# A change to a kernel

A Trainium2 kernel in Tile for eight cores. Each change is traced through the code before it is run; then its result is given, and at the end why.

## The inputs

From the reference program:

~~~python
kernel_name = 'mk_adj_ffn_d1_adj_512_3b07e3'
def setup_float32(seed: int = 0):
    np.random.seed(seed)
    _w = jnp.asarray
    def _rec_inputs():
        import jax
        import jax.numpy as jnp
        _gk = jax.random.key(0)
        x = -0.0005207 + 1.001 * jax.random.normal(jax.random.fold_in(_gk, 1), (4096, 512), jnp.float32)
        _w = (1.0 + jnp.arange(4096, dtype=jnp.float32)) ** -0.5
        _w = _w / _w.mean()
        _pij = jnp.clip(0.00390625 * _w[:, None] * _w[None, :], 0.0, 1.0)
        _a = jax.random.uniform(jax.random.fold_in(_gk, 2), (4096, 4096)) < _pij
        _af = _a.astype(jnp.float32)
        adj = _af
        return x, adj
    x, adj = _rec_inputs()
    def _L0_gnn_setup():
        import jax, jax.numpy as jnp
        import numpy as np
        N = 4096
        INPUT_DIM = 512
        KEY_DIM = 64
        OUT_DIM = 512
        N_HEADS = 8
        IDENTITY_BIAS = 0.01
        MASK_VAL = 1e+16
        def _xavier(key, shape, gain=np.sqrt(2.0)):
            std = gain * np.sqrt(2.0 / (shape[-2] + shape[-1]))
            return jax.random.normal(key, shape, dtype=jnp.float32) * np.float32(std)
        key = jax.random.key(0)
        kx, ka, kk, kq, kv, ko = jax.random.split(key, 6)
        node_matrix = jax.random.normal(kx, (N, INPUT_DIM), dtype=jnp.float32)
        adjacency_matrix = jax.random.bernoulli(ka, 0.01, (N, N)).astype(jnp.float32)
        Wks = _xavier(kk, (N_HEADS, INPUT_DIM, KEY_DIM))
        Wqs = _xavier(kq, (N_HEADS, INPUT_DIM, KEY_DIM))
        Wvs = _xavier(kv, (N_HEADS, INPUT_DIM, KEY_DIM))
        Wo = _xavier(ko, (N_HEADS, KEY_DIM, OUT_DIM))
        return {'node_matrix': node_matrix, 'adjacency_matrix': adjacency_matrix, 'Wks': Wks, 'Wqs': Wqs, 'Wvs': Wvs, 'Wo': Wo}
    _L0_gnn_all = _L0_gnn_setup()
    _L0_gnn_in = {k: v for k, v in _L0_gnn_all.items() if k in ('Wks', 'Wqs', 'Wvs', 'Wo', )}
    del _L0_gnn_all
    def _L0_ffn_setup():
        import jax, jax.numpy as jnp
        import numpy as np
        B, T, D = (4, 2048, 512)
        E, H, K = (8, 512, 2)
        key = jax.random.key(0)
        ks = jax.random.split(key, 8)
        s_in = 1.0 / np.sqrt(D)
        s_h = 1.0 / np.sqrt(H)
        return {'x': jax.random.normal(ks[0], (B, T, D), dtype=jnp.float32), 'Wg': jax.random.uniform(ks[1], (D, E), jnp.float32, -s_in, s_in), 'bg': jax.random.uniform(ks[2], (E,), jnp.float32, -s_in, s_in), 'W1': jax.random.uniform(ks[3], (E, D, H), jnp.float32, -s_in, s_in), 'b1': jax.random.uniform(ks[4], (E, H), jnp.float32, -s_in, s_in), 'W2': jax.random.uniform(ks[5], (E, H, H), jnp.float32, -s_h, s_h), 'b2': jax.random.uniform(ks[6], (E, H), jnp.float32, -s_h, s_h)}
    _L0_ffn_all = _L0_ffn_setup()
    _L0_ffn_in = {k: v for k, v in _L0_ffn_all.items() if k in ('Wg', 'bg', 'W1', 'b1', 'W2', 'b2', )}
    del _L0_ffn_all
    return {
        "x": x,
        "adj": adj,
        "L0_gnn_Wks": _L0_gnn_in["Wks"],
        "L0_gnn_Wqs": _L0_gnn_in["Wqs"],
        "L0_gnn_Wvs": _L0_gnn_in["Wvs"],
        "L0_gnn_Wo": _L0_gnn_in["Wo"],
        "L0_ffn_Wg": _L0_ffn_in["Wg"],
        "L0_ffn_bg": _L0_ffn_in["bg"],
        "L0_ffn_W1": _L0_ffn_in["W1"],
        "L0_ffn_b1": _L0_ffn_in["b1"],
        "L0_ffn_W2": _L0_ffn_in["W2"],
        "L0_ffn_b2": _L0_ffn_in["b2"],
    }
def setup_inputs():
    return {k: jnp.asarray(v).astype(jnp.bfloat16) for k, v in setup_float32(0).items()}
~~~

## The kernel

This version passes the check below.

~~~python
import math
import concourse.bass as bass
from concourse import mybir
BF = mybir.dt.bfloat16
F32 = mybir.dt.float32
AF = mybir.ActivationFunctionType
OP = mybir.AluOpType
AX = mybir.AxisListType
RANKS = ("core_a", "core_b", "hbm")
N, D, H, KD, E = 4096, 512, 8, 64, 8
NT = N // 8
P = 128
NC = NT // P
NP = H // 2
KT = D // P
VW = KD + 1
KVW = NT + NC * 2 * VW
LN_EPS = 1e-5
DIAG = math.exp(0.01)
EXP_SET = "natural_log_exp_and_others"
def input_shard_spec():
    return {"x": (RANKS, None), "adj": (RANKS, None)}
def kernel(tc, ins, outs):
    nc = tc.nc
    x, adj = ins["x"], ins["adj"]
    out = outs[0]
    groups = [list(range(8))]
    pid = nc.vector.partition_id()
    with (
        tc.tile_pool(name="const", bufs=1) as cst,
        tc.tile_pool(name="kv", bufs=1) as kvp,
        tc.tile_pool(name="adjn", bufs=1) as adjn,
        tc.tile_pool(name="adjt", bufs=2) as adjt,
        tc.tile_pool(name="pt", bufs=3) as ptp,
        tc.tile_pool(name="pm", bufs=4) as pmp,
        tc.tile_pool(name="wk", bufs=2) as wk,
        tc.tile_pool(name="wk1", bufs=1) as wk1,
        tc.tile_pool(name="dram", bufs=2, space=bass.MemoryType.DRAM) as drp,
        tc.tile_pool(name="sc", bufs=2, space=bass.MemoryType.PSUM) as scp,
        tc.tile_pool(name="pv", bufs=1, space=bass.MemoryType.PSUM) as pvp,
        tc.tile_pool(name="ms", bufs=2, space=bass.MemoryType.PSUM) as msp,
    ):
        nc.scalar.preload_act_table_set(EXP_SET)
        xs = cst.tile([P, NC, D], BF, name="xs")
        nc.sync.dma_start(out=xs[:], in_=x[:, :].rearrange("(t p) d -> p t d", p=P))
        wpool_cm = tc.tile_pool(name="wqkv", bufs=1)
        wp = wpool_cm.__enter__()
        wts = {}
        for nm in ("Wks", "Wqs", "Wvs"):
            w = wp.tile([P, KT, H, KD], BF, name=nm)
            src = ins["L0_gnn_" + nm]
            for k in range(KT):
                nc.sync.dma_start(
                    out=w[:, k], in_=src[:, k * P:(k + 1) * P, :].rearrange("h p c -> p h c")
                )
            wts[nm] = w
        adj_nat = []
        def load_adj(c):
            t = adjn.tile([P, N], BF, name="adj_nat")
            nc.sync.dma_start(out=t[:], in_=adj[c * P:(c + 1) * P, :])
            return t
        adj_nat.append(load_adj(0))
        ident = cst.tile([P, P], BF, name="ident")
        nc.vector.memset(ident[:], 1.0)
        nc.gpsimd.affine_select(
            out=ident[:], in_=ident[:], compare_op=OP.is_equal, fill=0.0, base=0,
            pattern=[[-1, P]], channel_multiplier=1,
        )
        eyeb = cst.tile([P, P], BF, name="eyeb")
        nc.vector.tensor_scalar_mul(eyeb[:], ident[:], DIAG)
        eps = cst.tile([P, 1], F32, name="eps")
        nc.vector.memset(eps[:], LN_EPS)
        sel = cst.tile([P, E, P], BF, name="sel")
        nc.vector.memset(sel[:], 1.0)
        nc.gpsimd.affine_select(
            out=sel[:], in_=sel[:], compare_op=OP.is_equal, fill=0.0, base=0,
            pattern=[[-1, E], [0, P]], channel_multiplier=1,
        )
        def layernorm(dst, src):
            st = wk.tile([P, 6], F32, name="ln_st")
            nc.vector.bn_stats(st[:], src)
            mv = wk.tile([P, 2], F32, name="ln_mv")
            nc.vector.bn_aggr(mv[:], st[:])
            lnv = wk.tile([P, 1], F32, name="ln_lv")
            nc.scalar.activation(lnv[:], mv[:, 1:2], AF.Ln, bias=eps[:])
            rstd = wk.tile([P, 1], F32, name="ln_rs")
            nc.scalar.activation(rstd[:], lnv[:], AF.Exp, scale=-0.5)
            nc.vector.tensor_scalar(dst, src, mv[:, 0:1], rstd[:], op0=OP.subtract, op1=OP.mult)
        xnT = wp.tile([P, KT, NT], BF, name="xnT")
        for t in range(NC):
            xn = wk.tile([P, D], BF, name="xn")
            layernorm(xn[:], xs[:, t, :])
            tp = scp.tile([P, KT, P], BF, name="sc")
            for k in range(KT):
                nc.tensor.transpose(tp[:, k, :], xn[:, k * P:(k + 1) * P], ident[:])
            nc.vector.tensor_copy(xnT[:, :, t * P:(t + 1) * P], tp[:])
        qT = cst.tile([P, NP, NT], BF, name="qT")
        kv_all = [kvp.tile([P, 8, KVW], BF, name=f"kv_all{p}") for p in range(NP)]
        kv_mine = [wp.tile([P, KVW], BF, name=f"kv_mine{p}") for p in range(NP)]
        for p in range(NP):
            nc.gpsimd.memset(kv_mine[p][:, NT:], 1.0)
        with tc.collective(
            replica_groups=groups, shared_outs=[t[:] for t in kv_all], sems=NP
        ) as cc:
            for p in range(NP):
                ps = scp.tile([P, NT], F32, name="sc")
                for k in range(KT):
                    nc.tensor.matmul(ps[:], wts["Wks"][:, k, 2 * p:2 * p + 2, :], xnT[:, k, :],
                                     start=k == 0, stop=k == KT - 1)
                nc.vector.tensor_copy(kv_mine[p][:, :NT], ps[:])
                ps = scp.tile([P, NC, 2, KD], F32, name="sc")
                for t in range(NC):
                    for k in range(KT):
                        nc.tensor.matmul(ps[:, t], xnT[:, k, t * P:(t + 1) * P],
                                         wts["Wvs"][:, k, 2 * p:2 * p + 2, :],
                                         start=k == 0, stop=k == KT - 1)
                nc.scalar.copy(
                    kv_mine[p][:, NT:].rearrange("p (t h v) -> p t h v", t=NC, h=2)[:, :, :, :KD],
                    ps[:],
                )
                cc.remote_dma_broadcast_einops(
                    kv_all[p][:], kv_mine[p][:], remote_sem=cc.sems[p], repeat="R p f -> S p R f"
                )
                ps = scp.tile([P, NT], F32, name="sc")
                for k in range(KT):
                    nc.tensor.matmul(ps[:], wts["Wqs"][:, k, 2 * p:2 * p + 2, :], xnT[:, k, :],
                                     start=k == 0, stop=k == KT - 1)
                nc.scalar.mul(qT[:, p, :], ps[:], KD ** -0.5)
            for p in range(NP):
                cc.wait_inc(cc.sems[p], 16, acquire=[kv_all[p][:]])
        def transpose_adj(c):
            an = adj_nat[c]
            off = pid * NT + c * P
            nc.vector.tensor_max(an[:, bass.ds(off, P)], an[:, bass.ds(off, P)], eyeb[:])
            at = adjt.tile([P, N // P, P], BF, name="adj_T")
            adj_T[c] = at
            for b in range(4):
                tp = msp.tile([P, 8, P], BF, name="ms")
                for j in range(8):
                    kt = b * 8 + j
                    nc.tensor.transpose(tp[:, j, :], an[:, kt * P:(kt + 1) * P], ident[:])
                nc.vector.tensor_copy(at[:, b * 8:(b + 1) * 8, :], tp[:])
                yield
        adj_T = [None] * NC
        for _ in transpose_adj(0):
            pass
        wpool_cm.__exit__(None, None, None)
        moe_cm = tc.tile_pool(name="moe", bufs=1, reuse_waits="tile")
        moe = moe_cm.__enter__()
        b1T = moe.tile([P, E, KT], BF, name="b1T")
        nc.sync.dma_start(out=b1T[:], in_=ins["L0_ffn_b1"][:, :].rearrange("e (m p) -> p e m", p=P))
        wg = moe.tile([P, KT, E], BF, name="wg")
        nc.sync.dma_start(out=wg[:], in_=ins["L0_ffn_Wg"][:, :].rearrange("(k p) e -> p k e", p=P))
        bg = moe.tile([P, E], BF, name="bg")
        nc.sync.dma_start(out=bg[:], in_=ins["L0_ffn_bg"][None, :].to_broadcast([P, E]))
        b2 = moe.tile([P, D], BF, name="b2")
        nc.vector.memset(b2[:], 0.0)
        nc.sync.dma_start(out=b2[:E, :], in_=ins["L0_ffn_b2"][:, :])
        wo = moe.tile([P, KT, D], BF, name="wo")
        nc.sync.dma_start(
            out=wo[:], in_=ins["L0_gnn_Wo"][:, :, :].rearrange("h k o -> (h k) o").rearrange(
                "(k p) o -> p k o", p=P)
        )
        adj_nat.append(load_adj(1))
        w1 = [moe.tile([P, KT, D], BF, name=f"w1_{e}") for e in range(E)]
        w2 = [moe.tile([P, KT, D], BF, name=f"w2_{e}") for e in range(E)]
        for e in range(E):
            nc.sync.dma_start(out=w1[e][:], in_=ins["L0_ffn_W1"][e].rearrange("(k p) o -> p k o", p=P))
        for e in range(E):
            nc.sync.dma_start(out=w2[e][:], in_=ins["L0_ffn_W2"][e].rearrange("(k p) o -> p k o", p=P))
        def attention(c, o_bf, fill):
            for p in range(NP):
                pv = [pvp.tile([P, 2 * VW], F32, name=f"pv{i}") for i in range(2)]
                kv = kv_all[p]
                for g in range(8):
                    s = scp.tile([P, 2, NT], F32, name="sc")
                    for j in range(NC):
                        for h in range(2):
                            nc.tensor.matmul(
                                s[:, h, j * P:(j + 1) * P],
                                kv[h * KD:(h + 1) * KD, g, j * P:(j + 1) * P],
                                qT[h * KD:(h + 1) * KD, p, c * P:(c + 1) * P],
                                start=True, stop=True,
                            )
                    pt = ptp.tile([P, 2, NT], BF, name="pt")
                    nc.scalar.activation(pt[:], s[:], AF.Exp)
                    pm = pmp.tile([P, 2, NT], BF, name="pm")
                    msk = adj_T[c][:, g * NC:(g + 1) * NC, :].rearrange("p a b -> p (a b)")
                    eng = nc.gpsimd if g % 4 == 1 else nc.vector
                    eng.tensor_tensor(pm[:], pt[:], msk[:, None, :].to_broadcast([P, 2, NT]),
                                      op=OP.mult)
                    for j in range(NC):
                        for h in range(2):
                            v0 = NT + (j * 2 + h) * VW
                            for f in range(2):
                                nc.tensor.matmul(
                                    pv[f][:, h * VW:(h + 1) * VW],
                                    pm[f * KD:(f + 1) * KD, h, j * P:(j + 1) * P],
                                    kv[f * KD:(f + 1) * KD, g, v0:v0 + VW],
                                    start=g == 0 and j == 0 and h == 0,
                                    stop=g == 7 and j == NC - 1 and h == 1,
                                    skip_group_check=True,
                                )
                    next(fill, None)
                oa = wk.tile([P, 2, VW], F32, name="oa")
                nc.vector.tensor_copy(oa[:], pv[0][:].rearrange("p (h v) -> p h v", h=2))
                ob = wk.tile([P, 2, VW], F32, name="ob")
                nc.vector.tensor_tensor(ob[:], oa[:], pv[1][:].rearrange("p (h v) -> p h v", h=2),
                                        op=OP.add)
                rc = wk.tile([P, 2, 1], F32, name="rc")
                nc.vector.reciprocal(rc[:], ob[:, :, KD:])
                for h in range(2):
                    nc.vector.tensor_scalar_mul(
                        o_bf[:, (2 * p + h) * KD:(2 * p + h + 1) * KD], ob[:, h, :KD], rc[:, h, :])
        def post(c, o_bf):
            last = c == NC - 1
            tp = msp.tile([P, KT, P], BF, name="ms")
            for k in range(KT):
                nc.tensor.transpose(tp[:, k, :], o_bf[:, k * P:(k + 1) * P], ident[:])
            oT = wk1.tile([P, KT, P], BF, name="oT")
            nc.vector.tensor_copy(oT[:], tp[:])
            yield
            ps = msp.tile([P, D], F32, name="ms")
            for k in range(KT):
                nc.tensor.matmul(ps[:], oT[:, k, :], wo[:, k, :], start=k == 0, stop=k == KT - 1)
            x1 = wk.tile([P, D], F32, name="x1")
            nc.vector.tensor_tensor(x1[:], ps[:], xs[:, c, :], op=OP.add)
            xn = wk1.tile([P, D], BF, name="xn2")
            layernorm(xn[:], x1[:])
            yield
            tp = msp.tile([P, KT, P], BF, name="ms")
            for k in range(KT):
                nc.tensor.transpose(tp[:, k, :], xn[:, k * P:(k + 1) * P], ident[:])
            xT = wk1.tile([P, KT, P], BF, name="xT2")
            nc.vector.tensor_copy(xT[:], tp[:])
            yield
            lg = msp.tile([P, E], F32, name="ms")
            for k in range(KT):
                nc.tensor.matmul(lg[:], xT[:, k, :], wg[:, k, :], start=k == 0, stop=k == KT - 1)
            lgs = wk1.tile([P, E], F32, name="lgs")
            nc.vector.tensor_tensor(lgs[:], lg[:], bg[:], op=OP.add)
            mx = wk1.tile([P, 8], F32, name="mx")
            nc.vector.max(mx[:], lgs[:])
            nm = wk1.tile([P, 1], F32, name="nm")
            nc.vector.tensor_scalar_mul(nm[:], mx[:, 0:1], -1.0)
            ge = wk1.tile([P, E], F32, name="ge")
            nc.scalar.activation(ge[:], lgs[:], AF.Exp, bias=nm[:])
            gm = wk1.tile([P, E], F32, name="gm")
            den = wk1.tile([P, 1], F32, name="den")
            nc.vector.scalar_tensor_tensor(gm[:], lgs[:], mx[:, 1:2], ge[:], op0=OP.is_ge,
                                           op1=OP.mult, accum_out=den[:])
            rd = wk1.tile([P, 1], F32, name="rd")
            nc.vector.reciprocal(rd[:], den[:])
            gp = wk1.tile([P, P], BF, name="gp")
            nc.gpsimd.memset(gp[:], 0.0)
            nc.vector.tensor_scalar_mul(gp[:, :E], gm[:], rd[:])
            gtp = msp.tile([P, P], BF, name="ms")
            nc.tensor.transpose(gtp[:], gp[:], ident[:])
            gT = wk1.tile([P, P], BF, name="gT")
            nc.vector.tensor_copy(gT[:], gtp[:])
            yield
            gbc = wk1.tile([P, E, P], BF, name="gbc")
            for b in range(2):
                gb = msp.tile([P, 4, P], F32, name="ms")
                for e in range(4):
                    nc.tensor.matmul(gb[:, e], sel[:, b * 4 + e, :], gT[:], start=True, stop=True)
                nc.vector.tensor_copy(gbc[:, b * 4:(b + 1) * 4, :], gb[:])
            yield
            hp = wk1.tile([P, E, KT, P], BF, name="hp")
            for e in range(E):
                ps = msp.tile([P, KT, P], F32, name="ms")
                for m in range(KT):
                    for k in range(KT):
                        nc.tensor.matmul(ps[:, m], w1[e][:, k, m * P:(m + 1) * P], xT[:, k, :],
                                         start=k == 0, stop=k == KT - 1)
                nc.vector.tensor_tensor(hp[:, e], ps[:],
                                        b1T[:, e, :, None].to_broadcast([P, KT, P]), op=OP.add)
                if last:
                    nc.scalar.activation(hp[:, e], hp[:, e], AF.Gelu)
                    nc.vector.tensor_tensor(hp[:, e], hp[:, e],
                                            gbc[:, e, None, :].to_broadcast([P, KT, P]), op=OP.mult)
                yield
            if not last:
                for b in range(2):
                    sl = slice(b * 4, (b + 1) * 4)
                    nc.scalar.activation(hp[:, sl], hp[:, sl], AF.Gelu)
                nc.scalar.preload_act_table_set(EXP_SET)
                for b in range(2):
                    sl = slice(b * 4, (b + 1) * 4)
                    nc.vector.tensor_tensor(hp[:, sl], hp[:, sl],
                                            gbc[:, sl, None, :].to_broadcast([P, 4, KT, P]), op=OP.mult)
            yield
            y = msp.tile([P, D], F32, name="ms")
            nc.tensor.matmul(y[:], gT[:], b2[:], start=True, stop=False)
            for e in range(E):
                for k in range(KT):
                    nc.tensor.matmul(y[:], hp[:, e, k, :], w2[e][:, k, :], start=False,
                                     stop=e == E - 1 and k == KT - 1)
                yield
            ot = wk1.tile([P, D], BF, name="ot")
            nc.vector.tensor_tensor(ot[:], y[:], x1[:], op=OP.add)
            oall = drp.tile([8, P, D], BF, name="oall")
            with tc.collective(replica_groups=groups, shared_outs=[oall[:]], sems=1) as cc:
                cc.remote_dma_broadcast_einops(oall[:], ot[:], remote_sem=cc.sems[0],
                                               repeat="R p f -> S R p f")
                cc.wait_inc(cc.sems[0], 16, acquire=[oall[:]])
            nc.sync.dma_start(
                out=out[:, :].rearrange("(r c p) d -> c r p d", r=8, c=NC)[c], in_=oall[:])
            yield
        def chain(*gens):
            for g_ in gens:
                yield from g_
        fill = chain(transpose_adj(1))
        for c in range(NC):
            if c >= 2:
                pass
            o_bf = wk.tile([P, D], BF, name="o_bf")
            attention(c, o_bf, fill)
            for _ in fill:
                pass
            if c + 2 < NC:
                adj_nat.append(load_adj(c + 2))
                fill = chain(post(c, o_bf), transpose_adj(c + 2))
            else:
                fill = post(c, o_bf)
        for _ in fill:
            pass
        moe_cm.__exit__(None, None, None)
~~~

## The check

Each version is built for the chip and then run in the instruction-level simulator with its race detector on. The run must end, and the outputs must be finite and agree with the reference within bounds. A version can fail by a data race, a semaphore race, a deadlock, NaN or inf, wrong values, a read of memory that it has not written, or a refusal by the build. The simulator fills memory that was never written with NaN and refuses most reads of bytes that still belong to an earlier tile. Tile gives a tile its slot at its first write; tiles of one tag take their slots in the order in which the code first writes them, while other ready work may be reordered; a deadlock over slots is found when the kernel is built. The race detector takes semaphore waits and drains, with what follows from them, as order. Queue order serves between TensorE's matmuls and transposes, except in the row-tile case below; on another engine it does not order a compute instruction's write after an earlier compute instruction's read, whatever the distance. It also counts as data races, when nothing orders them, two engines on one PSUM bank and 32-partition quadrant, reads included; two matmuls from different row tiles of one tiling mode into one bank and quadrant; and two Pool instructions in which different Q7 cores both read or both write the same 16 partitions, the cores being counted from each operand's start partition. A wait on an engine's compute instruction covers its earlier compute instructions. Most reads of SBUF or PSUM bytes last written under another tensor's name are refused, padding included.

## Change 1, to the kernel above

~~~diff
--- before.py
+++ after.py
@@ -17,6 +17,11 @@
 KVW = NT + NC * 2 * VW
 LN_EPS = 1e-5
 DIAG = math.exp(0.01)
+LAG = 4
+GROUPS = 8
+ORDERED = {
+    mybir.EngineType.PE, mybir.EngineType.Activation, mybir.EngineType.DVE, mybir.EngineType.Pool,
+}
 EXP_SET = "natural_log_exp_and_others"
 def input_shard_spec():
     return {"x": (RANKS, None), "adj": (RANKS, None)}
@@ -32,87 +37,116 @@
         tc.tile_pool(name="adjn", bufs=1) as adjn,
         tc.tile_pool(name="adjt", bufs=2) as adjt,
         tc.tile_pool(name="pt", bufs=3) as ptp,
-        tc.tile_pool(name="pm", bufs=4) as pmp,
+        tc.tile_pool(name="pm", bufs=LAG + 1) as pmp,
         tc.tile_pool(name="wk", bufs=2) as wk,
         tc.tile_pool(name="wk1", bufs=1) as wk1,
-        tc.tile_pool(name="dram", bufs=2, space=bass.MemoryType.DRAM) as drp,
         tc.tile_pool(name="sc", bufs=2, space=bass.MemoryType.PSUM) as scp,
         tc.tile_pool(name="pv", bufs=1, space=bass.MemoryType.PSUM) as pvp,
         tc.tile_pool(name="ms", bufs=2, space=bass.MemoryType.PSUM) as msp,
+        tc.manual_schedule(engines=ORDERED),
     ):
         nc.scalar.preload_act_table_set(EXP_SET)
         xs = cst.tile([P, NC, D], BF, name="xs")
-        nc.sync.dma_start(out=xs[:], in_=x[:, :].rearrange("(t p) d -> p t d", p=P))
+        for t in range(NC):
+            nc.sync.dma_start(out=xs[:, t, :], in_=x[t * P:(t + 1) * P, :])
         wpool_cm = tc.tile_pool(name="wqkv", bufs=1)
         wp = wpool_cm.__enter__()
+        an0 = adjn.tile([P, N], BF, name="adj_nat")
         wts = {}
-        for nm in ("Wks", "Wqs", "Wvs"):
-            w = wp.tile([P, KT, H, KD], BF, name=nm)
-            src = ins["L0_gnn_" + nm]
-            for k in range(KT):
-                nc.sync.dma_start(
-                    out=w[:, k], in_=src[:, k * P:(k + 1) * P, :].rearrange("h p c -> p h c")
-                )
-            wts[nm] = w
-        adj_nat = []
-        def load_adj(c):
-            t = adjn.tile([P, N], BF, name="adj_nat")
-            nc.sync.dma_start(out=t[:], in_=adj[c * P:(c + 1) * P, :])
-            return t
-        adj_nat.append(load_adj(0))
+        for p in range(NP):
+            for nm in ("Wks", "Wvs", "Wqs"):
+                w = wp.tile([P, KT, 2, KD], BF, name=f"{nm}{p}")
+                for h in range(2):
+                    nc.sync.dma_start(
+                        out=w[:, :, h, :],
+                        in_=ins["L0_gnn_" + nm][2 * p + h].rearrange("(k p) c -> p k c", p=P),
+                    )
+                wts[nm, p] = w
+            if p < 2:
+                sl = slice(p * N // 2, (p + 1) * N // 2)
+                nc.sync.dma_start(out=an0[:, sl], in_=adj[0:P, sl])
         ident = cst.tile([P, P], BF, name="ident")
         nc.vector.memset(ident[:], 1.0)
         nc.gpsimd.affine_select(
             out=ident[:], in_=ident[:], compare_op=OP.is_equal, fill=0.0, base=0,
             pattern=[[-1, P]], channel_multiplier=1,
         )
-        eyeb = cst.tile([P, P], BF, name="eyeb")
-        nc.vector.tensor_scalar_mul(eyeb[:], ident[:], DIAG)
         eps = cst.tile([P, 1], F32, name="eps")
         nc.vector.memset(eps[:], LN_EPS)
+        kv_mine = [wp.tile([P, KVW], BF, name=f"kv_mine{p}") for p in range(NP)]
+        for p in range(NP):
+            nc.gpsimd.memset(kv_mine[p][:, NT:], 1.0)
         sel = cst.tile([P, E, P], BF, name="sel")
-        nc.vector.memset(sel[:], 1.0)
+        nc.gpsimd.memset(sel[:], 1.0)
         nc.gpsimd.affine_select(
             out=sel[:], in_=sel[:], compare_op=OP.is_equal, fill=0.0, base=0,
             pattern=[[-1, E], [0, P]], channel_multiplier=1,
         )
-        def layernorm(dst, src):
+        eyeb = cst.tile([P, P], BF, name="eyeb")
+        nc.vector.tensor_scalar_mul(eyeb[:], ident[:], DIAG)
+        def ln_stats(src):
             st = wk.tile([P, 6], F32, name="ln_st")
             nc.vector.bn_stats(st[:], src)
             mv = wk.tile([P, 2], F32, name="ln_mv")
             nc.vector.bn_aggr(mv[:], st[:])
+            return mv
+        def ln_rstd(mv):
             lnv = wk.tile([P, 1], F32, name="ln_lv")
             nc.scalar.activation(lnv[:], mv[:, 1:2], AF.Ln, bias=eps[:])
             rstd = wk.tile([P, 1], F32, name="ln_rs")
             nc.scalar.activation(rstd[:], lnv[:], AF.Exp, scale=-0.5)
+            return rstd
+        def ln_apply(dst, src, mv, rstd):
             nc.vector.tensor_scalar(dst, src, mv[:, 0:1], rstd[:], op0=OP.subtract, op1=OP.mult)
         xnT = wp.tile([P, KT, NT], BF, name="xnT")
-        for t in range(NC):
-            xn = wk.tile([P, D], BF, name="xn")
-            layernorm(xn[:], xs[:, t, :])
+        stats = {}
+        def start_tile(t):
+            mv = ln_stats(xs[:, t, :])
+            stats[t] = (mv, ln_rstd(mv))
+        def finish_tile(t):
+            xn = wp.tile([P, D], BF, name=f"xn{t % 2}")
+            ln_apply(xn[:], xs[:, t, :], *stats[t])
             tp = scp.tile([P, KT, P], BF, name="sc")
             for k in range(KT):
                 nc.tensor.transpose(tp[:, k, :], xn[:, k * P:(k + 1) * P], ident[:])
-            nc.vector.tensor_copy(xnT[:, :, t * P:(t + 1) * P], tp[:])
+            nc.scalar.copy(xnT[:, :, t * P:(t + 1) * P], tp[:])
+        start_tile(0)
+        for t in range(1, NC):
+            start_tile(t)
+            finish_tile(t - 1)
+        finish_tile(NC - 1)
         qT = cst.tile([P, NP, NT], BF, name="qT")
         kv_all = [kvp.tile([P, 8, KVW], BF, name=f"kv_all{p}") for p in range(NP)]
-        kv_mine = [wp.tile([P, KVW], BF, name=f"kv_mine{p}") for p in range(NP)]
-        for p in range(NP):
-            nc.gpsimd.memset(kv_mine[p][:, NT:], 1.0)
+        adj_T = [None] * NC
+        def transpose_adj(c, an):
+            off = pid * NT + c * P
+            nc.vector.tensor_max(an[:, bass.ds(off, P)], an[:, bass.ds(off, P)], eyeb[:])
+            at = adjt.tile([P, N // P, P], BF, name="adj_T")
+            adj_T[c] = at
+            tp = None
+            for b in range(4):
+                prev = tp
+                tp = msp.tile([P, 8, P], BF, name="ms")
+                for j in range(8):
+                    kt = b * 8 + j
+                    nc.tensor.transpose(tp[:, j, :], an[:, kt * P:(kt + 1) * P], ident[:])
+                nc.vector.tensor_copy(at[:, b * 8:(b + 1) * 8, :], tp[:])
+                yield
         with tc.collective(
             replica_groups=groups, shared_outs=[t[:] for t in kv_all], sems=NP
         ) as cc:
+            ta = transpose_adj(0, an0)
             for p in range(NP):
                 ps = scp.tile([P, NT], F32, name="sc")
                 for k in range(KT):
-                    nc.tensor.matmul(ps[:], wts["Wks"][:, k, 2 * p:2 * p + 2, :], xnT[:, k, :],
+                    nc.tensor.matmul(ps[:], wts["Wks", p][:, k], xnT[:, k, :],
                                      start=k == 0, stop=k == KT - 1)
                 nc.vector.tensor_copy(kv_mine[p][:, :NT], ps[:])
                 ps = scp.tile([P, NC, 2, KD], F32, name="sc")
                 for t in range(NC):
                     for k in range(KT):
                         nc.tensor.matmul(ps[:, t], xnT[:, k, t * P:(t + 1) * P],
-                                         wts["Wvs"][:, k, 2 * p:2 * p + 2, :],
+                                         wts["Wvs", p][:, k],
                                          start=k == 0, stop=k == KT - 1)
                 nc.scalar.copy(
                     kv_mine[p][:, NT:].rearrange("p (t h v) -> p t h v", t=NC, h=2)[:, :, :, :KD],
@@ -123,85 +157,87 @@
                 )
                 ps = scp.tile([P, NT], F32, name="sc")
                 for k in range(KT):
-                    nc.tensor.matmul(ps[:], wts["Wqs"][:, k, 2 * p:2 * p + 2, :], xnT[:, k, :],
+                    nc.tensor.matmul(ps[:], wts["Wqs", p][:, k], xnT[:, k, :],
                                      start=k == 0, stop=k == KT - 1)
                 nc.scalar.mul(qT[:, p, :], ps[:], KD ** -0.5)
+                if p >= 1:
+                    next(ta, None)
+            for _ in ta:
+                pass
             for p in range(NP):
                 cc.wait_inc(cc.sems[p], 16, acquire=[kv_all[p][:]])
-        def transpose_adj(c):
-            an = adj_nat[c]
-            off = pid * NT + c * P
-            nc.vector.tensor_max(an[:, bass.ds(off, P)], an[:, bass.ds(off, P)], eyeb[:])
-            at = adjt.tile([P, N // P, P], BF, name="adj_T")
-            adj_T[c] = at
-            for b in range(4):
-                tp = msp.tile([P, 8, P], BF, name="ms")
-                for j in range(8):
-                    kt = b * 8 + j
-                    nc.tensor.transpose(tp[:, j, :], an[:, kt * P:(kt + 1) * P], ident[:])
-                nc.vector.tensor_copy(at[:, b * 8:(b + 1) * 8, :], tp[:])
-                yield
-        adj_T = [None] * NC
-        for _ in transpose_adj(0):
-            pass
         wpool_cm.__exit__(None, None, None)
         moe_cm = tc.tile_pool(name="moe", bufs=1, reuse_waits="tile")
         moe = moe_cm.__enter__()
-        b1T = moe.tile([P, E, KT], BF, name="b1T")
-        nc.sync.dma_start(out=b1T[:], in_=ins["L0_ffn_b1"][:, :].rearrange("e (m p) -> p e m", p=P))
+        def load_adj(c):
+            t = adjn.tile([P, N], BF, name="adj_nat")
+            nc.sync.dma_start(out=t[:], in_=adj[c * P:(c + 1) * P, :])
+            return t
+        b1n = moe.tile([E * KT, P], BF, name="b1n")
+        nc.sync.dma_start(out=b1n[:], in_=ins["L0_ffn_b1"][:, :].rearrange("e (m p) -> (e m) p", p=P))
+        an1 = load_adj(1)
+        wo = moe.tile([P, KT, D], BF, name="wo")
+        nc.sync.dma_start(
+            out=wo[:], in_=ins["L0_gnn_Wo"][:, :, :].rearrange("h k o -> (h k) o").rearrange(
+                "(k p) o -> p k o", p=P)
+        )
         wg = moe.tile([P, KT, E], BF, name="wg")
         nc.sync.dma_start(out=wg[:], in_=ins["L0_ffn_Wg"][:, :].rearrange("(k p) e -> p k e", p=P))
         bg = moe.tile([P, E], BF, name="bg")
         nc.sync.dma_start(out=bg[:], in_=ins["L0_ffn_bg"][None, :].to_broadcast([P, E]))
         b2 = moe.tile([P, D], BF, name="b2")
-        nc.vector.memset(b2[:], 0.0)
+        nc.gpsimd.memset(b2[:], 0.0)
         nc.sync.dma_start(out=b2[:E, :], in_=ins["L0_ffn_b2"][:, :])
-        wo = moe.tile([P, KT, D], BF, name="wo")
-        nc.sync.dma_start(
-            out=wo[:], in_=ins["L0_gnn_Wo"][:, :, :].rearrange("h k o -> (h k) o").rearrange(
-                "(k p) o -> p k o", p=P)
-        )
-        adj_nat.append(load_adj(1))
         w1 = [moe.tile([P, KT, D], BF, name=f"w1_{e}") for e in range(E)]
         w2 = [moe.tile([P, KT, D], BF, name=f"w2_{e}") for e in range(E)]
         for e in range(E):
             nc.sync.dma_start(out=w1[e][:], in_=ins["L0_ffn_W1"][e].rearrange("(k p) o -> p k o", p=P))
         for e in range(E):
             nc.sync.dma_start(out=w2[e][:], in_=ins["L0_ffn_W2"][e].rearrange("(k p) o -> p k o", p=P))
-        def attention(c, o_bf, fill):
-            for p in range(NP):
-                pv = [pvp.tile([P, 2 * VW], F32, name=f"pv{i}") for i in range(2)]
-                kv = kv_all[p]
-                for g in range(8):
-                    s = scp.tile([P, 2, NT], F32, name="sc")
-                    for j in range(NC):
-                        for h in range(2):
-                            nc.tensor.matmul(
-                                s[:, h, j * P:(j + 1) * P],
-                                kv[h * KD:(h + 1) * KD, g, j * P:(j + 1) * P],
-                                qT[h * KD:(h + 1) * KD, p, c * P:(c + 1) * P],
-                                start=True, stop=True,
-                            )
-                    pt = ptp.tile([P, 2, NT], BF, name="pt")
-                    nc.scalar.activation(pt[:], s[:], AF.Exp)
-                    pm = pmp.tile([P, 2, NT], BF, name="pm")
-                    msk = adj_T[c][:, g * NC:(g + 1) * NC, :].rearrange("p a b -> p (a b)")
-                    eng = nc.gpsimd if g % 4 == 1 else nc.vector
-                    eng.tensor_tensor(pm[:], pt[:], msk[:, None, :].to_broadcast([P, 2, NT]),
-                                      op=OP.mult)
-                    for j in range(NC):
-                        for h in range(2):
-                            v0 = NT + (j * 2 + h) * VW
-                            for f in range(2):
-                                nc.tensor.matmul(
-                                    pv[f][:, h * VW:(h + 1) * VW],
-                                    pm[f * KD:(f + 1) * KD, h, j * P:(j + 1) * P],
-                                    kv[f * KD:(f + 1) * KD, g, v0:v0 + VW],
-                                    start=g == 0 and j == 0 and h == 0,
-                                    stop=g == 7 and j == NC - 1 and h == 1,
-                                    skip_group_check=True,
-                                )
-                    next(fill, None)
+        b1T = moe.tile([P, E, KT], BF, name="b1T")
+        def bias_transpose():
+            tp = msp.tile([P, E * KT], BF, name="ms")
+            nc.tensor.transpose(tp[:], b1n[:], ident[:E * KT, :E * KT])
+            nc.vector.tensor_copy(b1T[:].rearrange("p e m -> p (e m)"), tp[:])
+            yield
+        def scores_exp_mask(c, p, g):
+            s = scp.tile([P, 2, NT], F32, name="sc")
+            for j in range(NC):
+                for h in range(2):
+                    nc.tensor.matmul(
+                        s[:, h, j * P:(j + 1) * P],
+                        kv_all[p][h * KD:(h + 1) * KD, g, j * P:(j + 1) * P],
+                        qT[h * KD:(h + 1) * KD, p, c * P:(c + 1) * P],
+                        start=True, stop=True,
+                    )
+            pt = ptp.tile([P, 2, NT], BF, name="pt")
+            nc.scalar.activation(pt[:], s[:], AF.Exp)
+            pm = pmp.tile([P, 2, NT], BF, name="pm")
+            msk = adj_T[c][:, g * NC:(g + 1) * NC, :].rearrange("p a b -> p (a b)")
+            eng = nc.gpsimd if g % 4 == 1 else nc.vector
+            eng.tensor_tensor(pm[:], pt[:], msk[:, None, :].to_broadcast([P, 2, NT]), op=OP.mult)
+            return pm
+        pvs = {}
+        o_bf = {}
+        def weighted_values(c, p, g, pm):
+            if g == 0:
+                pvs[c, p] = [pvp.tile([P, 2 * VW], F32, name=f"pv{i}") for i in range(2)]
+            pv = pvs[c, p]
+            for j in range(NC):
+                for h in range(2):
+                    v0 = NT + (j * 2 + h) * VW
+                    for f in range(2):
+                        nc.tensor.matmul(
+                            pv[f][:, h * VW:(h + 1) * VW],
+                            pm[f * KD:(f + 1) * KD, h, j * P:(j + 1) * P],
+                            kv_all[p][f * KD:(f + 1) * KD, g, v0:v0 + VW],
+                            start=g == 0 and j == 0 and h == 0,
+                            stop=g == GROUPS - 1 and j == NC - 1 and h == 1,
+                            skip_group_check=True,
+                        )
+            if g == GROUPS - 1:
+                if p == 0:
+                    o_bf[c] = wk.tile([P, D], BF, name="o_bf")
                 oa = wk.tile([P, 2, VW], F32, name="oa")
                 nc.vector.tensor_copy(oa[:], pv[0][:].rearrange("p (h v) -> p h v", h=2))
                 ob = wk.tile([P, 2, VW], F32, name="ob")
@@ -211,12 +247,13 @@
                 nc.vector.reciprocal(rc[:], ob[:, :, KD:])
                 for h in range(2):
                     nc.vector.tensor_scalar_mul(
-                        o_bf[:, (2 * p + h) * KD:(2 * p + h + 1) * KD], ob[:, h, :KD], rc[:, h, :])
-        def post(c, o_bf):
+                        o_bf[c][:, (2 * p + h) * KD:(2 * p + h + 1) * KD], ob[:, h, :KD], rc[:, h, :])
+        def post(c):
             last = c == NC - 1
+            ob = o_bf[c]
             tp = msp.tile([P, KT, P], BF, name="ms")
             for k in range(KT):
-                nc.tensor.transpose(tp[:, k, :], o_bf[:, k * P:(k + 1) * P], ident[:])
+                nc.tensor.transpose(tp[:, k, :], ob[:, k * P:(k + 1) * P], ident[:])
             oT = wk1.tile([P, KT, P], BF, name="oT")
             nc.vector.tensor_copy(oT[:], tp[:])
             yield
@@ -225,9 +262,16 @@
                 nc.tensor.matmul(ps[:], oT[:, k, :], wo[:, k, :], start=k == 0, stop=k == KT - 1)
             x1 = wk.tile([P, D], F32, name="x1")
             nc.vector.tensor_tensor(x1[:], ps[:], xs[:, c, :], op=OP.add)
+            mv = ln_stats(x1[:])
+            yield
+            if not last:
+                yield
+            rstd = ln_rstd(mv)
+            yield
             xn = wk1.tile([P, D], BF, name="xn2")
-            layernorm(xn[:], x1[:])
-            yield
+            ln_apply(xn[:], x1[:], mv, rstd)
+            if not last:
+                yield
             tp = msp.tile([P, KT, P], BF, name="ms")
             for k in range(KT):
                 nc.tensor.transpose(tp[:, k, :], xn[:, k * P:(k + 1) * P], ident[:])
@@ -243,8 +287,21 @@
             nc.vector.max(mx[:], lgs[:])
             nm = wk1.tile([P, 1], F32, name="nm")
             nc.vector.tensor_scalar_mul(nm[:], mx[:, 0:1], -1.0)
+            hp = wk1.tile([P, E, KT, P], BF, name="hp")
+            def layer1(e):
+                ps = msp.tile([P, KT, P], F32, name="ms")
+                for m in range(KT):
+                    for k in range(KT):
+                        nc.tensor.matmul(ps[:, m], w1[e][:, k, m * P:(m + 1) * P], xT[:, k, :],
+                                         start=k == 0, stop=k == KT - 1)
+                nc.vector.tensor_tensor(hp[:, e], ps[:],
+                                        b1T[:, e, :, None].to_broadcast([P, KT, P]), op=OP.add)
+            layer1(0)
+            yield
             ge = wk1.tile([P, E], F32, name="ge")
             nc.scalar.activation(ge[:], lgs[:], AF.Exp, bias=nm[:])
+            layer1(1)
+            yield
             gm = wk1.tile([P, E], F32, name="gm")
             den = wk1.tile([P, 1], F32, name="den")
             nc.vector.scalar_tensor_tensor(gm[:], lgs[:], mx[:, 1:2], ge[:], op0=OP.is_ge,
@@ -254,10 +311,16 @@
             gp = wk1.tile([P, P], BF, name="gp")
             nc.gpsimd.memset(gp[:], 0.0)
             nc.vector.tensor_scalar_mul(gp[:, :E], gm[:], rd[:])
+            if last:
+                for e in range(2):
+                    nc.scalar.activation(hp[:, e], hp[:, e], AF.Gelu)
+            layer1(2)
+            yield
             gtp = msp.tile([P, P], BF, name="ms")
             nc.tensor.transpose(gtp[:], gp[:], ident[:])
             gT = wk1.tile([P, P], BF, name="gT")
             nc.vector.tensor_copy(gT[:], gtp[:])
+            layer1(3)
             yield
             gbc = wk1.tile([P, E, P], BF, name="gbc")
             for b in range(2):
@@ -266,30 +329,28 @@
                     nc.tensor.matmul(gb[:, e], sel[:, b * 4 + e, :], gT[:], start=True, stop=True)
                 nc.vector.tensor_copy(gbc[:, b * 4:(b + 1) * 4, :], gb[:])
             yield
-            hp = wk1.tile([P, E, KT, P], BF, name="hp")
-            for e in range(E):
-                ps = msp.tile([P, KT, P], F32, name="ms")
-                for m in range(KT):
-                    for k in range(KT):
-                        nc.tensor.matmul(ps[:, m], w1[e][:, k, m * P:(m + 1) * P], xT[:, k, :],
-                                         start=k == 0, stop=k == KT - 1)
-                nc.vector.tensor_tensor(hp[:, e], ps[:],
-                                        b1T[:, e, :, None].to_broadcast([P, KT, P]), op=OP.add)
+            def gate(sl, n):
+                nc.vector.tensor_tensor(hp[:, sl], hp[:, sl],
+                                        gbc[:, sl, None, :].to_broadcast([P, n, KT, P]), op=OP.mult)
+            for e in range(4, E):
+                layer1(e)
                 if last:
-                    nc.scalar.activation(hp[:, e], hp[:, e], AF.Gelu)
-                    nc.vector.tensor_tensor(hp[:, e], hp[:, e],
-                                            gbc[:, e, None, :].to_broadcast([P, KT, P]), op=OP.mult)
+                    nc.scalar.activation(hp[:, e - 2], hp[:, e - 2], AF.Gelu)
+                    gate(slice(e - 4, e - 3), 1)
                 yield
             if not last:
                 for b in range(2):
                     sl = slice(b * 4, (b + 1) * 4)
                     nc.scalar.activation(hp[:, sl], hp[:, sl], AF.Gelu)
                 nc.scalar.preload_act_table_set(EXP_SET)
+                yield
                 for b in range(2):
-                    sl = slice(b * 4, (b + 1) * 4)
-                    nc.vector.tensor_tensor(hp[:, sl], hp[:, sl],
-                                            gbc[:, sl, None, :].to_broadcast([P, 4, KT, P]), op=OP.mult)
-            yield
+                    gate(slice(b * 4, (b + 1) * 4), 4)
+            else:
+                for e in range(E - 2, E):
+                    nc.scalar.activation(hp[:, e], hp[:, e], AF.Gelu)
+                for e in range(4, E):
+                    gate(slice(e, e + 1), 1)
             y = msp.tile([P, D], F32, name="ms")
             nc.tensor.matmul(y[:], gT[:], b2[:], start=True, stop=False)
             for e in range(E):
@@ -299,30 +360,45 @@
                 yield
             ot = wk1.tile([P, D], BF, name="ot")
             nc.vector.tensor_tensor(ot[:], y[:], x1[:], op=OP.add)
-            oall = drp.tile([8, P, D], BF, name="oall")
+            oall = adjn.tile([P, 8, D], BF, name="adj_nat")
             with tc.collective(replica_groups=groups, shared_outs=[oall[:]], sems=1) as cc:
                 cc.remote_dma_broadcast_einops(oall[:], ot[:], remote_sem=cc.sems[0],
-                                               repeat="R p f -> S R p f")
+                                               repeat="R p f -> S p R f")
                 cc.wait_inc(cc.sems[0], 16, acquire=[oall[:]])
             nc.sync.dma_start(
-                out=out[:, :].rearrange("(r c p) d -> c r p d", r=8, c=NC)[c], in_=oall[:])
+                out=out[:, :].rearrange("(r c p) d -> c p r d", r=8, c=NC)[c], in_=oall[:])
             yield
         def chain(*gens):
             for g_ in gens:
                 yield from g_
-        fill = chain(transpose_adj(1))
-        for c in range(NC):
-            if c >= 2:
+        def fills(c):
+            if c == 0:
+                yield from bias_transpose()
+                yield from transpose_adj(1, an1)
+                return
+            if c + 1 < NC:
+                yield from transpose_adj(c + 1, load_adj(c + 1))
+            yield from post(c - 1)
+        steps = [(c, p, g) for c in range(NC) for p in range(NP) for g in range(GROUPS)]
+        pms = {}
+        per = NP * GROUPS
+        fill = None
+        for i in range(len(steps) + LAG):
+            if i < len(steps):
+                pms[i] = scores_exp_mask(*steps[i])
+            if i >= LAG and i % per == LAG and i < len(steps):
                 pass
-            o_bf = wk.tile([P, D], BF, name="o_bf")
-            attention(c, o_bf, fill)
-            for _ in fill:
-                pass
-            if c + 2 < NC:
-                adj_nat.append(load_adj(c + 2))
-                fill = chain(post(c, o_bf), transpose_adj(c + 2))
-            else:
-                fill = post(c, o_bf)
+            if fill is not None:
+                next(fill, None)
+            if i >= LAG:
+                weighted_values(*steps[i - LAG], pms.pop(i - LAG))
+            if i < len(steps) and i % per == LAG - 1:
+                if fill is not None:
+                    for _ in fill:
+                        pass
+                fill = fills(i // per)
         for _ in fill:
             pass
+        for _ in post(NC - 1):
+            pass
         moe_cm.__exit__(None, None, None)
~~~

### Trace

1. Hunks in order.
 - Constants `LAG = 4`, `GROUPS = 8` and `ORDERED`. `pm` goes from 4 to `LAG + 1` = 5 slots, the DRAM pool goes, and `tc.manual_schedule(engines=ORDERED)` fixes code order on four engines.
 - `xs` loads per chunk; weights become per-pair tiles `f"{nm}{p}"` [128,4,2,64]; `an0` loads in two halves.
 - `sel` memset and `kv_mine` memsets sit on Pool early. LayerNorm is split in three, `xn` moves to `wp` as `xn0`/`xn1`, and the `xnT` copy goes to ScalarE.
 - `transpose_adj(0, an0)` moves inside the collective.
 - `b1n` [32,128] is loaded and transposed by `bias_transpose`. `b2` memset moves to Pool.
 - Attention becomes `scores_exp_mask` and, four steps later, `weighted_values`. `post` is re-cut, with `layer1` calls moved up.
 - `oall` becomes an SBUF tile of tag `adj_nat`, [128,8,512]; `fills` and the step loop replace the chunk loop.

2. SBUF is nearly full, so bytes are added per partition, padded to 32.
 - const: 4096+256+256+32+2048+4096 = 10784.
 - kv: KVW = 512+4·2·65 = 1032, so 4·8·2064 = 66048.
 - adjn 8192, adjt 16384, pt 6144, pm 5·2048 = 10240.
 - wk: four small LN tags 256, oa and ob 2·1088, rc 64, x1 4096, o_bf 2048, giving 8640.
 - wk1: oT, xn2, xT2, ot 4096; seven small ones 224; gp and gT 512; gbc 2048; hp 8192, giving 15072.
 - moe: 65536+4096+1024+64+32+64+256 = 71072.
 
 The total is 212576. The Trainium skill's SBUF page gives about 208 KiB usable, 212992. That leaves a few hundred bytes. The earlier version summed to 212320 (pm one slot fewer, two `xn` slots in wk, no `b1n`), so growth is 256. `wqkv` is far smaller than `moe`. It fits, narrowly.

3. PSUM: `sc` 2 slots of 2 banks, `pv0`, `pv1`, and `ms` 2 slots make 8 banks. `bias_transpose` uses the tag `ms`, [128,32] bf16, inside one bank.

4. Input reshapes. `w[:, :, h, :]` is [128,4,64], and the source `[2 * p + h].rearrange("(k p) c -> p k c")` has the same shape. `wts["Wks", p][:, k]` is [128,2,64], holding the heads 2p and 2p+1 that the old slice gave. Both halves of `an0` are written before `tensor_max`, whose offset is a register; transposes of all 32 blocks come afterward. No column is left unwritten.

5. Can the LN prologue run out of slots under a fixed order? `wk` has two. The order is start(0), start(1), finish(0), start(2), finish(1), start(3), finish(2), finish(3). At start(2), `mv` needs slot 0, whose last reader is `ln_apply` in finish(0), already earlier. `xn0` for t=2 waits for the transposes of t=0, also earlier. Closed.

6. Bias. `b1n` row e·4+m holds b1[e, m·128+p]. The transpose takes `ident[:E * KT, :E * KT]`, a 32×32 identity, contracts over 32 partitions and fills [128,32]; the copy into `b1T` viewed as "p (e m)" puts each in place. It is the first item of `fills(0)`, at i=4, while `layer1` first reads `b1T` in `fills(1)`. Does its 32-row tile collide? The bank was freed by a VectorE copy and holds no other matmul. No.

7. The step loop: can an in-order engine wait on something later in the code?
 - i=0..3: scores only; at i=3 `fill = fills(0)`.
 - i=4: scores write pm number 4 into the fifth slot; then `weighted_values(step 0)`. i=5: pm 5 needs slot 0, released by `weighted_values` of step 0 at i=4.
 - `pt` has 3 slots, each read by its mask at once; `sc` 2 slots, each read by its exp at once.
 - i=12: step 8 is (0,1,0), the new `pv0`/`pv1`; the `oa` and `ob` reads of step 7 were issued at i=11.
 - i=35: step 31 ends `o_bf[0]`; then the old fill drains and `fills(1)` starts. So `post(0)` reads a complete `o_bf`.
 - i=131: step 127 ends `o_bf[3]`; `post(2)` drains, then `post(3)` runs.
 
 Every slot's releasing reader precedes the next first write. No cycle.

8. `adj_T[1]` is made in `fills(0)` at i=5..8 and first read at i=32. `adj_T[2]` is made in `fills(1)` from i=36; its slot belonged to `adj_T[0]`, last read by the mask at i=31. `adj_T[3]` is made from i=68, after `adj_T[1]`'s last mask at i=63. Closed.

9. `post` internals. On `ms`, lg, `layer1`, gtp, gb and y follow one another; y stays open over yields, but the same generator makes all `ms` tiles of that period and y is read before the next two. For the last chunk: Gelu 0,1 after `layer1(1)`; in the loop e=4..7, Gelu 2..5 and gates 0..3; then Gelu 6,7 and gates 4..7. Each expert gets bias, Gelu, gate once. For other chunks both halves are done, and gates precede y's matmuls. The `ge` Exp comes before those Gelus; in non-last chunks `preload_act_table_set(EXP_SET)` follows them.

10. `oall` in the single `adj_nat` slot. Sequence: an0, an1, adj(2), oall(0), adj(3), oall(1), oall(2), oall(3). Can a peer write into this core's slot while its transposes still read adj(2)? The tile is in `shared_outs`, and a collective has ready signals for which peers wait. Locally the transposes precede the collective in code. adj(3) waits for the output DMA that reads oall(0). Each core sends before it waits, all in the same order, so no cross-core cycle. How the ready signal is tied to the slot is not printed, so a little risk stays.

11. Layout. "R p f -> S p R f" is the form used for `kv_all`, and [128,8,512] matches. The output view "(r c p) d -> c p r d"[c] is [128,8,512], so rank r's rows reach r·512+c·128+p. Correct.

12. Engine legality. ScalarE reads bf16 PSUM in `nc.scalar.copy`, which the PSUM page allows for any dtype. Pool touches only SBUF, from partition 0 each time. Score row tiles h=0,1 still write separate banks, and `pv[f]` likewise. `start` at g=0, j=0, h=0 clears that bank only; `fill` matmuls write `ms` banks.

13. Weighing: no fault follows from the lines. The riskiest new access is the remote write into `adj_nat`, closed by `shared_outs=[oall[:]]` with its ready handshake and by `wait_inc(..., 16, acquire=[oall[:]])`. The few hundred bytes of spare SBUF come next. The forecast is a pass.

Verdict before the run: it passes the check (chance of passing: 82 in 100).

### Result

The version passed the check.

## Why change 1 passed

A near version deadlocked:

~~~text
concourse.bass_interp.DeadlockException: Deadlock detected!
Tile adj_nat_2553 (needed by I-2554, InstRemoteDMABroadcastHostgenTriggerAnt from kernel.py::364) is waiting for a slot of tag 'adj_nat' (without tag= or offset=, a tile's tag is its name) of pool 'adjn' (bufs=1); all of that tag's slots are held by adj_nat_1569.
Tile ms_2709 (needed by I-2710, InstMatmult from kernel.py::132) is waiting for a slot of tag 'ms' (without tag= or offset=, a tile's tag is its name) of pool 'ms' (bufs=2); all of that tag's slots are held by ms_2631, ms_2670.
[cut]
~~~

From that version to this one:

~~~diff
--- before.py
+++ after.py
@@ -378,8 +378,6 @@
                 return
             if c + 1 < NC:
-                an = load_adj(c + 1)
+                yield from transpose_adj(c + 1, load_adj(c + 1))
             yield from post(c - 1)
-            if c + 1 < NC:
-                yield from transpose_adj(c + 1, an)
         steps = [(c, p, g) for c in range(NC) for p in range(NP) for g in range(GROUPS)]
         pms = {}
~~~

The single `adj_nat` slot is where the near version broke. `adjn` has `bufs=1`, and `oall = adjn.tile([P, 8, D], BF, name="adj_nat")` shares that tag with the adjacency tiles. An adjacency tile keeps the slot until the transposes in `transpose_adj` have read it, so those must come in code before the collective of `post` that first writes `oall`, because `tc.manual_schedule(engines=ORDERED)` keeps TensorE, ScalarE, VectorE and Pool each in code order, and these engines wait for one another's tiles.

`fills` does this: `yield from transpose_adj(c + 1, load_adj(c + 1))` comes before `yield from post(c - 1)`.

The near version loaded `an` first, ran `post(c - 1)`, and transposed last. The message shows `adj_nat_2553`, needed by the remote-broadcast trigger I-2554, waiting while `adj_nat_1569` holds the slot: the tile's readers stood behind the write that needed its slot. The message gives only the tag, but the code settles the tiles: `oall` is the only tile of that tag that a remote broadcast writes, so it is `adj_nat_2553`, and `adj_nat_1569` is an adjacency tile from `load_adj`, the tile of that tag first written just before it. The second line shows `ms_2709` waiting for the `ms` slots held by `ms_2631` and `ms_2670`. The stalled instruction, from line 132 of kernel.py, is the transpose in `transpose_adj`, so a reader of the adjacency tile is itself stuck; how the holders of its `ms` slots are blocked is not shown.

The rule is from the code and the message: with one slot, and engines kept in code order that wait for one another's tiles, a reader of one tile must precede in code the first write of the next if it would otherwise wait, through its data or its engine's order, for that write or for work behind it. Nothing of the near version reached a chip, since Tile found the deadlock while building.

The trace in hindsight. The forecast was right. Step 10 decided it: it gives the slot sequence "an0, an1, adj(2), oall(0), adj(3), oall(1), oall(2), oall(3)", which agrees with the code, and states that locally the transposes precede the collective. Step 7's "No cycle" covers `pm`, `pt`, `sc` and the `pv` tags, step 8 covers `adj_T` and step 9 covers `ms`.

Recounted, the 212576 bytes of step 2 stand, as do i=35, i=36, i=68 and i=131 in steps 7 and 8.

Step 10's tie between ready signal and slot rested on lines not printed. The pass settles that doubt, and the space question of step 2, for build and simulator only; a chip run is not run.

To carry over. When a new tile is given the tag of a one-slot pool and engines follow code order, list the tag's tiles in order and check that every reader of each tile is issued before the first write of the next.
